# First full kernel for the embedding-gather, two-layer CIN and dense top tower, in raw Bass with hand-placed semaphores

A Trainium2 kernel in raw Bass, reviewed for correctness before it was run.

## The reference

~~~python
import numpy as np
import jax
import jax.numpy as jnp
def _softmax(x, axis=-1):
    return jax.nn.softmax(x, axis=axis)
def _gelu(x):
    return jax.nn.gelu(x, approximate=True)
def _silu(x):
    return jax.nn.silu(x)
def _sigmoid(x):
    return jax.nn.sigmoid(x)
def _layernorm(x, axis=-1, eps=1e-05):
    m = jnp.mean(x, axis=axis, keepdims=True)
    v = jnp.var(x, axis=axis, keepdims=True)
    return (x - m) / jnp.sqrt(v + eps)
def _scatter_add(tgt, idx, src, axis=0):
    return tgt.at[idx].add(src)
def _segment_sum(src, seg, n):
    return jax.ops.segment_sum(src, seg, n)
kernel_name = 'mk_dlrm_tower_d1_rec_r8_656ded'
def setup_inputs(seed: int=0):
    np.random.seed(seed)
    _w = jnp.asarray
    def _rec_inputs():
        import jax
        import jax.numpy as jnp
        _tk = jax.random.key(seed)
        dense_ctx = jax.random.normal(jax.random.fold_in(_tk, 190), (512, 16), jnp.float32)
        ids = jnp.stack([jax.random.randint(jax.random.fold_in(_tk, 200 + f), (512,), 0, v, jnp.int32) for f, v in enumerate([1250, 125000, 12500, 125000, 1000, 125000, 1000, 12500, 12500, 1250, 1000, 1000, 1250, 1250, 125000, 1000, 125000, 1000, 125000, 1250, 125000, 12500, 1000, 1250, 12500, 12500])], axis=1)
        tbl_0 = 0.05 * jax.random.normal(jax.random.fold_in(_tk, 500 + 0), (1250, 32), jnp.float32)
        tbl_1 = 0.05 * jax.random.normal(jax.random.fold_in(_tk, 500 + 1), (125000, 32), jnp.float32)
        tbl_2 = 0.05 * jax.random.normal(jax.random.fold_in(_tk, 500 + 2), (12500, 32), jnp.float32)
        tbl_3 = 0.05 * jax.random.normal(jax.random.fold_in(_tk, 500 + 3), (125000, 32), jnp.float32)
        tbl_4 = 0.05 * jax.random.normal(jax.random.fold_in(_tk, 500 + 4), (1000, 32), jnp.float32)
        tbl_5 = 0.05 * jax.random.normal(jax.random.fold_in(_tk, 500 + 5), (125000, 32), jnp.float32)
        tbl_6 = 0.05 * jax.random.normal(jax.random.fold_in(_tk, 500 + 6), (1000, 32), jnp.float32)
        tbl_7 = 0.05 * jax.random.normal(jax.random.fold_in(_tk, 500 + 7), (12500, 32), jnp.float32)
        tbl_8 = 0.05 * jax.random.normal(jax.random.fold_in(_tk, 500 + 8), (12500, 32), jnp.float32)
        tbl_9 = 0.05 * jax.random.normal(jax.random.fold_in(_tk, 500 + 9), (1250, 32), jnp.float32)
        tbl_10 = 0.05 * jax.random.normal(jax.random.fold_in(_tk, 500 + 10), (1000, 32), jnp.float32)
        tbl_11 = 0.05 * jax.random.normal(jax.random.fold_in(_tk, 500 + 11), (1000, 32), jnp.float32)
        tbl_12 = 0.05 * jax.random.normal(jax.random.fold_in(_tk, 500 + 12), (1250, 32), jnp.float32)
        tbl_13 = 0.05 * jax.random.normal(jax.random.fold_in(_tk, 500 + 13), (1250, 32), jnp.float32)
        tbl_14 = 0.05 * jax.random.normal(jax.random.fold_in(_tk, 500 + 14), (125000, 32), jnp.float32)
        tbl_15 = 0.05 * jax.random.normal(jax.random.fold_in(_tk, 500 + 15), (1000, 32), jnp.float32)
        tbl_16 = 0.05 * jax.random.normal(jax.random.fold_in(_tk, 500 + 16), (125000, 32), jnp.float32)
        tbl_17 = 0.05 * jax.random.normal(jax.random.fold_in(_tk, 500 + 17), (1000, 32), jnp.float32)
        tbl_18 = 0.05 * jax.random.normal(jax.random.fold_in(_tk, 500 + 18), (125000, 32), jnp.float32)
        tbl_19 = 0.05 * jax.random.normal(jax.random.fold_in(_tk, 500 + 19), (1250, 32), jnp.float32)
        tbl_20 = 0.05 * jax.random.normal(jax.random.fold_in(_tk, 500 + 20), (125000, 32), jnp.float32)
        tbl_21 = 0.05 * jax.random.normal(jax.random.fold_in(_tk, 500 + 21), (12500, 32), jnp.float32)
        tbl_22 = 0.05 * jax.random.normal(jax.random.fold_in(_tk, 500 + 22), (1000, 32), jnp.float32)
        tbl_23 = 0.05 * jax.random.normal(jax.random.fold_in(_tk, 500 + 23), (1250, 32), jnp.float32)
        tbl_24 = 0.05 * jax.random.normal(jax.random.fold_in(_tk, 500 + 24), (12500, 32), jnp.float32)
        tbl_25 = 0.05 * jax.random.normal(jax.random.fold_in(_tk, 500 + 25), (12500, 32), jnp.float32)
        _rk = jax.random.fold_in(_tk, 7)
        W_top1 = 0.0606339 * jax.random.normal(jax.random.fold_in(_tk, 801), (272, 512), jnp.float32)
        W_top2 = 0.0441942 * jax.random.normal(jax.random.fold_in(_tk, 802), (512, 256), jnp.float32)
        W_top3 = 0.0625 * jax.random.normal(jax.random.fold_in(_tk, 803), (256, 1), jnp.float32)
        b_top1 = jnp.zeros((512,), jnp.float32)
        b_top2 = jnp.zeros((256,), jnp.float32)
        return (dense_ctx, ids, tbl_0, tbl_1, tbl_2, tbl_3, tbl_4, tbl_5, tbl_6, tbl_7, tbl_8, tbl_9, tbl_10, tbl_11, tbl_12, tbl_13, tbl_14, tbl_15, tbl_16, tbl_17, tbl_18, tbl_19, tbl_20, tbl_21, tbl_22, tbl_23, tbl_24, tbl_25, W_top1, b_top1, W_top2, b_top2, W_top3)
    dense_ctx, ids, tbl_0, tbl_1, tbl_2, tbl_3, tbl_4, tbl_5, tbl_6, tbl_7, tbl_8, tbl_9, tbl_10, tbl_11, tbl_12, tbl_13, tbl_14, tbl_15, tbl_16, tbl_17, tbl_18, tbl_19, tbl_20, tbl_21, tbl_22, tbl_23, tbl_24, tbl_25, W_top1, b_top1, W_top2, b_top2, W_top3 = _rec_inputs()
    def _L0_rec_setup():
        import jax, jax.numpy as jnp
        import numpy as np
        M_FIELDS = 26
        H1 = 128
        H2 = 128
        BATCH = 256
        EMB_K = 32
        def _cin_layer(x_prev, x0, W, b):
            return jnp.einsum('bik,bjk,hij->bhk', x_prev, x0, W) + b[None, :, None]
        key = jax.random.key(seed)
        k0, k1, k2, k3, k4 = jax.random.split(key, 5)
        inputs = jax.random.normal(k0, (BATCH, M_FIELDS, EMB_K), dtype=jnp.float32)
        W1 = jax.random.normal(k1, (H1, M_FIELDS, M_FIELDS), dtype=jnp.float32) * 0.05
        b1 = jax.random.normal(k2, (H1,), dtype=jnp.float32) * 0.05
        W2 = jax.random.normal(k3, (H2, H1, M_FIELDS), dtype=jnp.float32) * 0.05
        b2 = jax.random.normal(k4, (H2,), dtype=jnp.float32) * 0.05
        return {'inputs': inputs, 'W1': W1, 'b1': b1, 'W2': W2, 'b2': b2}
    _L0_rec_all = _L0_rec_setup()
    _L0_rec_in = {k: v for k, v in _L0_rec_all.items() if k in ('W1', 'b1', 'W2', 'b2')}
    del _L0_rec_all
    return {'dense_ctx': dense_ctx, 'ids': ids, 'tbl_0': tbl_0, 'tbl_1': tbl_1, 'tbl_2': tbl_2, 'tbl_3': tbl_3, 'tbl_4': tbl_4, 'tbl_5': tbl_5, 'tbl_6': tbl_6, 'tbl_7': tbl_7, 'tbl_8': tbl_8, 'tbl_9': tbl_9, 'tbl_10': tbl_10, 'tbl_11': tbl_11, 'tbl_12': tbl_12, 'tbl_13': tbl_13, 'tbl_14': tbl_14, 'tbl_15': tbl_15, 'tbl_16': tbl_16, 'tbl_17': tbl_17, 'tbl_18': tbl_18, 'tbl_19': tbl_19, 'tbl_20': tbl_20, 'tbl_21': tbl_21, 'tbl_22': tbl_22, 'tbl_23': tbl_23, 'tbl_24': tbl_24, 'tbl_25': tbl_25, 'W_top1': W_top1, 'b_top1': b_top1, 'W_top2': W_top2, 'b_top2': b_top2, 'W_top3': W_top3, 'L0_rec_W1': _L0_rec_in['W1'], 'L0_rec_b1': _L0_rec_in['b1'], 'L0_rec_W2': _L0_rec_in['W2'], 'L0_rec_b2': _L0_rec_in['b2']}
def reference(dense_ctx, ids, tbl_0, tbl_1, tbl_2, tbl_3, tbl_4, tbl_5, tbl_6, tbl_7, tbl_8, tbl_9, tbl_10, tbl_11, tbl_12, tbl_13, tbl_14, tbl_15, tbl_16, tbl_17, tbl_18, tbl_19, tbl_20, tbl_21, tbl_22, tbl_23, tbl_24, tbl_25, W_top1, b_top1, W_top2, b_top2, W_top3, L0_rec_W1, L0_rec_b1, L0_rec_W2, L0_rec_b2):
    import jax
    import jax.numpy as jnp
    def _L0_rec_ref(inputs, W1, b1, W2, b2):
        import jax, jax.numpy as jnp
        import numpy as np
        M_FIELDS = 26
        H1 = 128
        H2 = 128
        BATCH = 256
        EMB_K = 32
        def _cin_layer(x_prev, x0, W, b):
            return jnp.einsum('bik,bjk,hij->bhk', x_prev, x0, W) + b[None, :, None]
        x1 = _cin_layer(inputs, inputs, W1, b1)
        x2 = _cin_layer(x1, inputs, W2, b2)
        res = jnp.concatenate([x1, x2], axis=1)
        return jnp.sum(res, axis=-1)
    e = jnp.stack([tbl_0[ids[:, 0]], tbl_1[ids[:, 1]], tbl_2[ids[:, 2]], tbl_3[ids[:, 3]], tbl_4[ids[:, 4]], tbl_5[ids[:, 5]], tbl_6[ids[:, 6]], tbl_7[ids[:, 7]], tbl_8[ids[:, 8]], tbl_9[ids[:, 9]], tbl_10[ids[:, 10]], tbl_11[ids[:, 11]], tbl_12[ids[:, 12]], tbl_13[ids[:, 13]], tbl_14[ids[:, 14]], tbl_15[ids[:, 15]], tbl_16[ids[:, 16]], tbl_17[ids[:, 17]], tbl_18[ids[:, 18]], tbl_19[ids[:, 19]], tbl_20[ids[:, 20]], tbl_21[ids[:, 21]], tbl_22[ids[:, 22]], tbl_23[ids[:, 23]], tbl_24[ids[:, 24]], tbl_25[ids[:, 25]]], axis=1)
    z = _L0_rec_ref(e, L0_rec_W1, L0_rec_b1, L0_rec_W2, L0_rec_b2)
    z = z.reshape(z.shape[0], -1)
    h = jnp.concatenate([z, dense_ctx], axis=1)
    h = jnp.maximum(h @ W_top1 + b_top1, 0.0)
    h = jnp.maximum(h @ W_top2 + b_top2, 0.0)
    y = h @ W_top3
    return y
_drawn_inputs = setup_inputs
def setup_inputs(seed=0):
    import zlib
    import numpy as np
    out = dict(_drawn_inputs(seed))
    spreads = {'b_top1': (0.0, 0.8), 'b_top2': (0.0, 0.8)}
    factors = {'tbl_0': 8.0,
     'tbl_1': 8.0,
     'tbl_2': 8.0,
     'tbl_3': 8.0,
     'tbl_4': 8.0,
     'tbl_5': 8.0,
     'tbl_6': 8.0,
     'tbl_7': 8.0,
     'tbl_8': 8.0,
     'tbl_9': 8.0,
     'tbl_10': 8.0,
     'tbl_11': 8.0,
     'tbl_12': 8.0,
     'tbl_13': 8.0,
     'tbl_14': 8.0,
     'tbl_15': 8.0,
     'tbl_16': 8.0,
     'tbl_17': 8.0,
     'tbl_18': 8.0,
     'tbl_19': 8.0,
     'tbl_20': 8.0,
     'tbl_21': 7.699,
     'tbl_22': 8.0,
     'tbl_23': 8.0,
     'tbl_24': 8.0,
     'tbl_25': 8.0,
     'L0_rec_W1': 7.937,
     'L0_rec_W2': 4.169,
     'dense_ctx': 5.189}
    for name, (base, spread) in spreads.items():
        noise = np.random.default_rng([zlib.crc32(name.encode()), seed]).standard_normal(out[name].shape)
        drawn = base * np.exp(spread * noise) if base else spread * noise
        out[name] = jnp.asarray(drawn.astype(out[name].dtype))
    for name, factor in factors.items():
        out[name] = (out[name] * factor).astype(out[name].dtype)
    return out
~~~

## The kernel

A first version; none has passed the check yet.

The kernel gathers 26 embeddings per sample, forms the 351 unordered field products, and sums them over the embedding dimension against a block-diagonal copy of the embeddings. One set of matmuls thus yields all pair sums and triple sums. The first CIN layer's weights are symmetrised and folded into the second layer's weights once at the start, with a row of ones carrying `b1`. Each tile of 128 samples then needs only accumulating matmuls for `z`, followed by the three-layer top. Four engines run their own loops over four tiles, ordered by counting semaphores with initial credits.

~~~python
import concourse.bass as bass
from concourse import mybir
from contextlib import ExitStack
BATCH = 512
FIELDS = 26
EMB = 32
H = 128
DENSE = 16
TOP1, TOP2 = 512, 256
P = 128
TILES = BATCH // P
GROUPS = P // EMB
SLOTS = P // GROUPS
COLS = FIELDS + 1
BD_W = GROUPS * COLS
PER_BANK = 4
BANKS = 4
RUNS = SLOTS // PER_BANK
PAIR_J = [range(0, 15), range(15, 21), range(21, 26)]
PAIR_TILES = len(PAIR_J)
FIRST = [sum(j + 1 for j in range(js[0])) for js in PAIR_J]
COUNT = [sum(j + 1 for j in js) for js in PAIR_J]
ROWS = [COUNT[0] + 1, COUNT[1], COUNT[2]]
ONE_ROW = COUNT[0]
START = [0, ROWS[0], ROWS[0] + ROWS[1]]
ALL_ROWS = sum(ROWS)
L_CHUNK = 4
L_CHUNKS = -(-FIELDS // L_CHUNK)
BT1_AT = 0
BT2_AT = BT1_AT + TOP1 // P
WT3_AT = BT2_AT + TOP2 // P
B1_AT = WT3_AT + TOP2 // P
B2_AT = B1_AT + 1
VECS = B2_AT + 1
def row_of(t, j):
    return START[t] + j * (j + 1) // 2 - FIRST[t]
def build(nc, ids, tables, dense, w1, b1, w2, b2, wt1, bt1, wt2, bt2, wt3, out):
    fp32, int32 = mybir.dt.float32, mybir.dt.int32
    ALU = mybir.AluOpType
    ACT = mybir.ActivationFunctionType
    ctx = ExitStack()
    with ctx:
        def sb(name, shape, dt=fp32):
            return ctx.enter_context(nc.sbuf_tensor(name, shape, dt))
        def sem(name):
            return ctx.enter_context(nc.semaphore(name))
        idx = sb("idx", [P, TILES * FIELDS], int32)
        w1_sb = sb("w1_sb", [H, FIELDS, FIELDS])
        w2_sb = sb("w2_sb", [H, H, FIELDS])
        vec_sb = sb("vec_sb", [VECS, P])
        dense_sb = sb("dense_sb", [P, TILES, DENSE])
        wt1_sb = sb("wt1_sb", [H, 2, TOP1])
        wt1d_sb = sb("wt1d_sb", [DENSE, TOP1])
        wt2_sb = sb("wt2_sb", [P, TOP1 // P, TOP2])
        ident = sb("ident", [P, P])
        w1s = sb("w1s", [H, ALL_ROWS])
        w1p = sb("w1p", [P, PAIR_TILES, H])
        w2t = sb("w2t", [H, FIELDS, H])
        fold = sb("fold", [P, PAIR_TILES, FIELDS, H])
        b2x = sb("b2x", [H, 1])
        dense_t = sb("dense_t", [DENSE, BATCH])
        vec_t = sb("vec_t", [P, VECS])
        bt1_sb, bt2_sb = vec_t[:, BT1_AT:BT2_AT], vec_t[:, BT2_AT:WT3_AT]
        wt3_sb, b1_sb, b2_sb = vec_t[:, WT3_AT:B1_AT], vec_t[:, B1_AT:B2_AT], vec_t[:, B2_AT:VECS]
        emb = sb("emb", [P, TILES * FIELDS * EMB])
        emb_t = sb("emb_t", [P, FIELDS, SLOTS])
        pairs = sb("pairs", [P, ALL_ROWS, SLOTS])
        diag = sb("diag", [P, SLOTS, GROUPS, COLS])
        triples = sb("triples", [P, PAIR_TILES, COLS, P])
        z_sb = sb("z_sb", [H, 2, P])
        h1_sb = sb("h1_sb", [P, TOP1 // P, P])
        h2_sb = sb("h2_sb", [P, TOP2 // P, P])
        y_sb = sb("y_sb", [1, BATCH])
        tri_ps = ctx.enter_context(nc.psum_tensor("tri_ps", [P, BANKS, 512], fp32))
        z_ps = ctx.enter_context(nc.psum_tensor("z_ps", [P, 512], fp32))
        h1_ps = ctx.enter_context(nc.psum_tensor("h1_ps", [P, 512], fp32))
        h2_ps = ctx.enter_context(nc.psum_tensor("h2_ps", [P, 512], fp32))
        y_ps = ctx.enter_context(nc.psum_tensor("y_ps", [P, 512], fp32))
        ids_in = sem("ids_in")
        w1_in = sem("w1_in")
        w2_in = sem("w2_in")
        top_in = sem("top_in")
        dense_in = sem("dense_in")
        vecs_in = sem("vecs_in")
        emb_in = [sem(f"emb_in{f}") for f in range(FIELDS)]
        ident_made = sem("ident_made")
        cleared = sem("cleared")
        halved = sem("halved")
        w1s_made = sem("w1s_made")
        b1_put = sem("b1_put")
        trans_ps = sem("trans_ps")
        trans_used = sem("trans_used")
        fold_ps = sem("fold_ps")
        fold_used = sem("fold_used")
        emb_ready = sem("emb_ready")
        diag_ready = sem("diag_ready")
        pairs_ready = sem("pairs_ready")
        tri_ready = sem("tri_ready")
        tri_used = sem("tri_used")
        z_ready, z_used = sem("z_ready"), sem("z_used")
        h1_ready, h1_used = sem("h1_ready"), sem("h1_used")
        h2_ready, h2_used = sem("h2_ready"), sem("h2_used")
        y_ready, y_used = sem("y_ready"), sem("y_used")
        y_out = sem("y_out")
        TRANS = L_CHUNKS + 2
        VECS_AT = 3 * P
        FOLDS = PAIR_TILES * L_CHUNKS
        block = ctx.enter_context(nc.Block())
        @block.sync
        def _(sp):
            sp.dma_start(idx[:].rearrange("p (t f) -> p t f", f=FIELDS),
                         ids.rearrange("(t p) f -> p t f", p=P)).then_inc(ids_in, 16)
            sp.dma_start(w2_sb[:], w2).then_inc(w2_in, 16)
            sp.dma_start(wt2_sb[:], wt2.rearrange("(c p) n -> p c n", p=P)).then_inc(top_in, 16)
            sp.dma_start(wt1_sb[:], wt1[0:2 * H, :].rearrange("(c p) n -> p c n", p=H)).then_inc(top_in, 16)
            sp.dma_start(wt1d_sb[:], wt1[2 * H:2 * H + DENSE, :]).then_inc(top_in, 16)
            sp.wait_ge(y_used, TILES)
            sp.dma_start(out.rearrange("b x -> x b"), y_sb[:]).then_inc(y_out, 16)
            sp.wait_ge(y_out, 16)
        @block.gpsimd
        def _(pool):
            nc.gpsimd.memset(ident[:], 0.0).then_inc(ident_made, 1)
            pool.wait_ge(ident_made, 1)
            nc.gpsimd.affine_select(out=ident[:], in_=ident[:], compare_op=ALU.not_equal, fill=1.0, base=0,
                                    pattern=[[-1, P]], channel_multiplier=1).then_inc(ident_made, 1)
            pool.wait_ge(ids_in, 16)
            for t in range(TILES):
                for f in range(FIELDS):
                    if t:
                        pool.wait_ge(emb_in[f], 16 * t)
                    col = (t * FIELDS + f) * EMB
                    i = t * FIELDS + f
                    nc.gpsimd.indirect_dma_start(
                        out=emb[:, col:col + EMB], out_offset=None, in_=tables[f],
                        in_offset=bass.IndirectOffsetOnAxis(ap=idx[:, i:i + 1], axis=0)).then_inc(emb_in[f], 16)
        @block.vector
        def _(dve):
            nc.vector.memset(diag[:], 0.0).then_inc(cleared, 1)
            nc.vector.memset(pairs[:, ONE_ROW, :], 1.0).then_inc(cleared, 1)
            dve.wait_ge(cleared, 2)
            for g in range(GROUPS):
                nc.vector.memset(diag[EMB * g:EMB * (g + 1), :, g, FIELDS:COLS], 1.0).then_inc(cleared, 1)
            dve.wait_ge(w1_in, 16)
            d = w1_sb[:].rearrange("h i j -> h (i j)")[:, 0:FIELDS * FIELDS:FIELDS + 1]
            nc.vector.tensor_scalar(d, d, 0.5, None, ALU.mult).then_inc(halved, 1)
            dve.wait_ge(halved, 1)
            for t, js in enumerate(PAIR_J):
                for j in js:
                    at = row_of(t, j)
                    last = nc.vector.tensor_tensor(w1s[:, at:at + j + 1], w1_sb[:, 0:j + 1, j],
                                                   w1_sb[:, j, 0:j + 1], ALU.add)
            last.then_inc(w1s_made, 1)
            with dve.Fori(0, TILES) as n:
                for f in range(FIELDS):
                    dve.wait_ge(emb_in[f], n * 16 + 16)
                nc.vector.transpose(emb_t[:].rearrange("p f s -> p (f s)"),
                                    emb[:, bass.ds(n * (FIELDS * EMB), FIELDS * EMB)]).then_inc(emb_ready, 1)
                dve.wait_ge(emb_ready, n + 1)
                for t, js in enumerate(PAIR_J):
                    dve.wait_ge(tri_ready, n * (RUNS * PAIR_TILES) + RUNS * (t + 1))
                    for j in js:
                        at = row_of(t, j)
                        last = nc.vector.tensor_tensor(
                            pairs[:, at:at + j + 1, :], emb_t[:, 0:j + 1, :],
                            emb_t[:, j:j + 1, :].broadcast_to([P, j + 1, SLOTS]), ALU.mult)
                    last.then_inc(pairs_ready, 1)
                    if t == 0:
                        dve.wait_ge(tri_ready, n * (RUNS * PAIR_TILES) + RUNS * PAIR_TILES)
                        for g in range(GROUPS):
                            rows = slice(EMB * g, EMB * (g + 1))
                            last = nc.vector.tensor_copy(diag[rows, :, g, 0:FIELDS],
                                                         emb_t[rows, :, :].rearrange("p f s -> p s f"))
                        last.then_inc(diag_ready, 1)
        @block.tensor
        def _(pe):
            def transposed(c, parts):
                if c >= BANKS:
                    pe.wait_ge(trans_used, c - BANKS + 1)
                for o, src in parts:
                    rows, cols = src.shape[1], src.shape[0]
                    last = nc.tensor.transpose(tri_ps[0:rows, c % BANKS, o:o + cols], src, ident[0:cols, 0:cols])
                last.then_inc(trans_ps, 1)
            pe.wait_ge(ident_made, 2)
            pe.wait_ge(w2_in, 16)
            for c in range(L_CHUNKS):
                ls = range(c * L_CHUNK, min(FIELDS, (c + 1) * L_CHUNK))
                parts = [((l - ls[0]) * H, w2_sb[:, :, l]) for l in ls]
                if c == L_CHUNKS - 1:
                    pe.wait_ge(vecs_in, 80)
                    parts.append((VECS_AT, vec_sb[:]))
                transposed(c, parts)
            pe.wait_ge(dense_in, 16)
            transposed(L_CHUNKS, [(t * P, dense_sb[:, t, :]) for t in range(TILES)])
            pe.wait_ge(w1s_made, 1)
            pe.wait_ge(b1_put, 3)
            transposed(L_CHUNKS + 1, [(t * H, w1s[:, START[t]:START[t] + ROWS[t]]) for t in range(PAIR_TILES)])
            for c in range(FOLDS):
                t, lc = c // L_CHUNKS, c % L_CHUNKS
                ls = slice(lc * L_CHUNK, min(FIELDS, (lc + 1) * L_CHUNK))
                pe.wait_ge(trans_used, min(TRANS, TRANS + c - BANKS + 1) if c < BANKS else TRANS)
                if c >= BANKS:
                    pe.wait_ge(fold_used, c - BANKS + 1)
                bank = (TRANS + c) % BANKS
                n_cols = (ls.stop - ls.start) * H
                nc.tensor.matmul(tri_ps[0:ROWS[t], bank, 0:n_cols], w1s[:, START[t]:START[t] + ROWS[t]],
                                 w2t[:, ls, :], start=True, stop=True).then_inc(fold_ps, 1)
            pe.wait_ge(fold_used, FOLDS)
            pe.wait_ge(top_in, 48)
            pe.sem_inc(tri_ready, RUNS * PAIR_TILES)
            with pe.Fori(0, TILES) as n:
                for t in range(PAIR_TILES):
                    pe.wait_ge(pairs_ready, n * PAIR_TILES + (t + 1))
                    if t == 0:
                        pe.wait_ge(diag_ready, n + 1)
                    for r in range(RUNS):
                        run = t * RUNS + r
                        pe.wait_ge(tri_used, n * (RUNS * PAIR_TILES) + run + 1)
                        for q in range(PER_BANK):
                            s = r * PER_BANK + q
                            last = nc.tensor.matmul(
                                tri_ps[0:ROWS[t], run % BANKS, q * BD_W:(q + 1) * BD_W],
                                pairs[:, START[t]:START[t] + ROWS[t], s],
                                diag[:, s, :, :].rearrange("p g l -> p (g l)"), start=True, stop=True)
                        last.then_inc(tri_ready, 1)
                for t in range(PAIR_TILES):
                    pe.wait_ge(tri_used, n * (RUNS * PAIR_TILES) + BANKS + RUNS * (t + 1))
                    for l in range(FIELDS):
                        nc.tensor.matmul(z_ps[:, P:2 * P], fold[0:ROWS[t], t, l, :], triples[0:ROWS[t], t, l, :],
                                         start=(t == 0 and l == 0), stop=(t == PAIR_TILES - 1 and l == FIELDS - 1))
                for t in range(PAIR_TILES):
                    last = nc.tensor.matmul(z_ps[:, 0:P], w1p[0:ROWS[t], t, :], triples[0:ROWS[t], t, FIELDS, :],
                                            start=(t == 0), stop=(t == PAIR_TILES - 1))
                last.then_inc(z_ready, 1)
                pe.wait_ge(z_used, n + 1)
                for m in range(TOP1 // P):
                    cols = slice(m * P, (m + 1) * P)
                    nc.tensor.matmul(h1_ps[:, cols], wt1d_sb[:, cols], dense_t[:, bass.ds(n * P, P)],
                                     start=True, stop=False)
                    for c in range(2):
                        last = nc.tensor.matmul(h1_ps[:, cols], wt1_sb[:, c, cols], z_sb[:, c, :],
                                                start=False, stop=(c == 1))
                last.then_inc(h1_ready, 1)
                pe.wait_ge(h1_used, n + 1)
                for m in range(TOP2 // P):
                    cols = slice(m * P, (m + 1) * P)
                    for c in range(TOP1 // P):
                        last = nc.tensor.matmul(h2_ps[:, cols], wt2_sb[:, c, cols], h1_sb[:, c, :],
                                                start=(c == 0), stop=(c == TOP1 // P - 1))
                last.then_inc(h2_ready, 1)
                pe.wait_ge(h2_used, n + 1)
                for c in range(TOP2 // P):
                    last = nc.tensor.matmul(y_ps[0:1, 0:P], wt3_sb[:, c:c + 1], h2_sb[:, c, :],
                                            start=(c == 0), stop=(c == TOP2 // P - 1))
                last.then_inc(y_ready, 1)
        @block.scalar
        def _(act):
            act.dma_start(w1_sb[:], w1).then_inc(w1_in, 16)
            for at, v in ((BT1_AT, bt1), (BT2_AT, bt2), (WT3_AT, wt3.rearrange("n o -> (n o)")), (B1_AT, b1), (B2_AT, b2)):
                rows = v.shape[0] // P
                act.dma_start(vec_sb[at:at + rows, :], v.rearrange("(c p) -> c p", p=P)).then_inc(vecs_in, 16)
            act.dma_start(dense_sb[:], dense.rearrange("(t p) d -> p t d", p=P)).then_inc(dense_in, 16)
            for c in range(L_CHUNKS):
                ls = slice(c * L_CHUNK, min(FIELDS, (c + 1) * L_CHUNK))
                act.wait_ge(trans_ps, c + 1)
                if c == L_CHUNKS - 1:
                    vecs = tri_ps[:, c % BANKS, VECS_AT:VECS_AT + VECS]
                    nc.scalar.copy(vec_t[:], vecs).then_inc(b1_put, 1)
                    nc.scalar.copy(w1s[:, ONE_ROW:ONE_ROW + 1], vecs[:, B1_AT:B2_AT]).then_inc(b1_put, 1)
                    nc.scalar.mul(b2x[:], vecs[:, B2_AT:VECS], float(EMB)).then_inc(b1_put, 1)
                nc.scalar.copy(w2t[:, ls, :].rearrange("p l h -> p (l h)"),
                               tri_ps[:, c % BANKS, 0:(ls.stop - ls.start) * H]).then_inc(trans_used, 1)
            c = L_CHUNKS
            act.wait_ge(trans_ps, c + 1)
            nc.scalar.copy(dense_t[:], tri_ps[0:DENSE, c % BANKS, 0:BATCH]).then_inc(trans_used, 1)
            c = L_CHUNKS + 1
            act.wait_ge(trans_ps, c + 1)
            for t in range(PAIR_TILES):
                last = nc.scalar.copy(w1p[0:ROWS[t], t, :], tri_ps[0:ROWS[t], c % BANKS, t * H:(t + 1) * H])
            last.then_inc(trans_used, 1)
            for c in range(FOLDS):
                t, lc = c // L_CHUNKS, c % L_CHUNKS
                ls = slice(lc * L_CHUNK, min(FIELDS, (lc + 1) * L_CHUNK))
                act.wait_ge(fold_ps, c + 1)
                nc.scalar.copy(fold[0:ROWS[t], t, ls, :].rearrange("p l h -> p (l h)"),
                               tri_ps[0:ROWS[t], (TRANS + c) % BANKS,
                                      0:(ls.stop - ls.start) * H]).then_inc(fold_used, 1)
            act.wait_ge(fold_used, FOLDS)
            act.wait_ge(b1_put, 3)
            act.sem_inc(tri_used, BANKS)
            with act.Fori(0, TILES) as n:
                for t in range(PAIR_TILES):
                    for r in range(RUNS):
                        run = t * RUNS + r
                        act.wait_ge(tri_ready, n * (RUNS * PAIR_TILES) + RUNS * PAIR_TILES + run + 1)
                        dst = triples[0:ROWS[t], t, :, :].rearrange("p l (g s) -> p s g l", g=GROUPS)
                        nc.scalar.copy(dst[:, r * PER_BANK:(r + 1) * PER_BANK, :, :],
                                       tri_ps[0:ROWS[t], run % BANKS, 0:PER_BANK * BD_W].rearrange(
                                           "p (s g l) -> p s g l", g=GROUPS, l=COLS)).then_inc(tri_used, 1)
                act.wait_ge(z_ready, n + 1)
                nc.scalar.copy(z_sb[:, 0, :], z_ps[:, 0:P])
                nc.scalar.activation(z_sb[:, 1, :], z_ps[:, P:2 * P], ACT.Identity,
                                     bias=b2x[:, 0:1]).then_inc(z_used, 1)
                act.wait_ge(h1_ready, n + 1)
                for m in range(TOP1 // P):
                    last = nc.scalar.activation(h1_sb[:, m, :], h1_ps[:, m * P:(m + 1) * P], ACT.Relu,
                                                bias=bt1_sb[:, m:m + 1])
                last.then_inc(h1_used, 1)
                act.wait_ge(h2_ready, n + 1)
                for m in range(TOP2 // P):
                    last = nc.scalar.activation(h2_sb[:, m, :], h2_ps[:, m * P:(m + 1) * P], ACT.Relu,
                                                bias=bt2_sb[:, m:m + 1])
                last.then_inc(h2_used, 1)
                act.wait_ge(y_ready, n + 1)
                nc.scalar.copy(y_sb[:, bass.ds(n * P, P)], y_ps[0:1, 0:P]).then_inc(y_used, 1)
def kernel(**inputs):
    import numpy as np
    import concourse.bacc as bacc
    from concourse.bass_utils import run_bass_kernel_spmd as run
    nc = bacc.Bacc("TRN2", target_bir_lowering=False, num_devices=1)
    arrays = {}
    def arg(name):
        a = np.ascontiguousarray(inputs[name])
        arrays["in_" + name] = a
        return nc.dram_tensor("in_" + name, a.shape, mybir.dt.from_np(a.dtype), kind="ExternalInput").ap()
    args = [arg("ids"), [arg(f"tbl_{f}") for f in range(FIELDS)]]
    args += [arg(name) for name in ("dense_ctx", "L0_rec_W1", "L0_rec_b1", "L0_rec_W2", "L0_rec_b2",
                                    "W_top1", "b_top1", "W_top2", "b_top2", "W_top3")]
    out = nc.dram_tensor("out_y", (BATCH, 1), mybir.dt.float32, kind="ExternalOutput").ap()
    build(nc, *args, out)
    r = run(nc, [arrays], core_ids=[0])
    return r.results[0]["out_y"]
~~~

## The check

The check is the build for the chip, then a run in the instruction-level simulator with its race detector on. The run must end, and the outputs must be finite and agree with the reference within bounds. The ways it can end:

A. it passes
B. a data race: two accesses to the same memory (SBUF, PSUM or DRAM) that nothing orders, a PSUM bank conflict among them
C. a semaphore race: a wait that different increments can meet, or an increment or clear that is not ordered with a wait and can change what the wait sees
D. deadlock or hang: instructions wait on each other for ever, whether the build finds the cycle, the simulator stops, or the run times out
E. NaN or inf turns up in an output or on the way
F. wrong values: finite, but they differ from the reference by more than the check allows
G. a read of memory that was never written or still holds another tile's data, or an access out of bounds
H. the build refuses the kernel: no space, an operand or instruction that the hardware rules do not allow, or a check of the builder such as low-precision accumulation
I. the chip stops the program with an error

## The review, before the run

**Algebra and layout.** `COUNT` is 120, 111, 120. `ROWS` is 121, 111, 120, `START` is 0, 121, 232, and `ALL_ROWS` is 352. `row_of` fills each range without gaps, and `ONE_ROW` = 120 belongs to no pair. Halving the stride-27 diagonal (26 elements) makes `W1[i,j]+W1[j,i]` right at i = j. The 32x32 block transpose gives `emb_t[32g+e, f, s]`, and `triples` stores column g*32+s, which matches the sample order of `dense_t`. The ones row yields 32*b1 in the pair sum and b1 times the sum of e_l in the triples. `b2x` is 32*b2. All safe.

**Space.** PSUM uses 4+1+1+1+1 = 8 banks. SBUF comes to about 209,400 bytes per partition. The Trainium skill's SBUF page leaves about 208 KiB (212,992 bytes) after the descriptor scratch, so it fits with roughly 3.5 KiB spare.

**Setup banks.**
- Transpose chunk c waits `trans_used >= c-3`.
- Folds 0 to 3 use banks 1, 2, 3, 0, last used by chunks 5 to 8. They wait for 6, 7, 8, 9, which is exact.
- Later folds wait `fold_used >= c-3`.
- `w1s` is ordered by `w1s_made` and by `b1_put` 3. `vecs_in` 80 is five DMAs and `top_in` 48 is three, each waited at its full sum.

**Loop credits.**
- `tri_used` starts at 4. Global run R needs run R-4 evacuated, which is 4+(R-4)+1 = R+1; the code waits `n*24+run+1`. Since 24 is a multiple of 4, banks stay aligned over trips.
- `tri_ready` starts at 24. DVE reuses pair tile t at `n*24+8(t+1)`, after the previous trip's reads of that tile. `diag` is reused at `n*24+24`.
- ACT waits `n*24+24+run+1`, the exact run.
- The `z` matmuls wait `n*24+4+8(t+1)`, so all eight copies of tile t are done.
- No cycle: DVE's trip-n waits need only PE's trip n-1, whose inputs DVE has already signalled.

**Reuse.** `triples` is rewritten only after ACT has passed `z_ready`. `z_ps`, `h1_ps` and `h2_ps` are guarded by their `_used` waits. `y_ps` has no direct PE wait on `y_used`. However, the next y matmul follows `h2_used` n+2, which ACT raises after its earlier y copy, so it is ordered.

**PSUM accumulation.** The two groups in `z_ps` share a bank but run one after the other, as do the column groups of `h1_ps` and `h2_ps`. The Trainium skill's PSUM page says a start clears bits over the whole bank but not data, so finished groups survive.

**Gathers.** There is one semaphore per field, and `pool.wait_ge(emb_in[f], 16 * t)` keeps one gather in flight on each. DVE's `n*16+16` therefore names one gather, and each tile has its own columns in `emb`.

**Uninitialised reads.** `diag` is zeroed, waited on, then given ones and copies. The four ones memsets are never waited on directly, but `diag_ready` comes from a later DVE instruction. `vec_sb` has all ten rows loaded. `triples` gets all 32 slots from eight runs of four.

**Same-engine hazards.** Read-after-write and overlapping writes have waits: `cleared`, `halved`, `emb_ready`, and `b1_put` before ACT reads its biases.

**Least trust.** The next trip's `nc.vector.transpose` overwrites `emb_t` with no wait after the last `tensor_tensor` that reads it. This is write-after-read on one in-order engine. The Trainium skill's Vector page reports stale data for read-after-write, and says the next op does not start until the pipe empties, so the order should hold. A strict detector could still object. Second, the fold matmul passes a three-dimensional `w2t[:, ls, :]` against a flat output. The element counts agree (512, or 256 in the last chunk), but a strict shape check would refuse it.

**Numerics.** Everything is fp32 with short sums, and the reassociation is harmless.

Chances: A 62%, B 12%, C 3%, D 3%, E 1%, F 4%, G 2%, H 12%, I 1%.

Forecast: A

## The result

The version failed with a data race.

~~~text
RaceCondition: Single-core race (core 0)
WRITE(emb_t) without proper synchronization with prior op READ(emb_t) which is DVE instruction #64, but this WRITE is only synchronized with DVE instructions through #34.
Prior Instruction I-582 : DVE TensorTensor out=[dt.float32@pairs_set+10432:[[11264, 128], [1, 832]]] in=[dt.float32@emb_t_set:[[832, 128], [1, 832]], dt.float32@emb_t_set+800:[[832, 128], [0, 26], [1, 32]]] op=AluOpType.mult  update:S[pairs_ready]++1
Current Instruction I-531 : DVE StreamTranspose out=[dt.float32@emb_t_set:[[832, 128], [1, 832]]] in=[dt.float32@emb_set:R[DVE_tmp_536][[3328, 128], [1, 832]]]  update:S[emb_ready]++1
~~~

## The repair

A later version passed the same check. Against the failing version:

~~~diff
--- before.py
+++ after.py
@@ -62,7 +62,7 @@
         vec_t = sb("vec_t", [P, VECS])
         bt1_sb, bt2_sb = vec_t[:, BT1_AT:BT2_AT], vec_t[:, BT2_AT:WT3_AT]
         wt3_sb, b1_sb, b2_sb = vec_t[:, WT3_AT:B1_AT], vec_t[:, B1_AT:B2_AT], vec_t[:, B2_AT:VECS]
-        emb = sb("emb", [P, TILES * FIELDS * EMB])
+        emb = sb("emb", [P, 2, FIELDS * EMB])
         emb_t = sb("emb_t", [P, FIELDS, SLOTS])
         pairs = sb("pairs", [P, ALL_ROWS, SLOTS])
         diag = sb("diag", [P, SLOTS, GROUPS, COLS])
@@ -125,21 +125,24 @@
                                     pattern=[[-1, P]], channel_multiplier=1).then_inc(ident_made, 1)
             pool.wait_ge(ids_in, 16)
             for t in range(TILES):
+                if t >= 2:
+                    pool.wait_ge(emb_ready, t - 1)
                 for f in range(FIELDS):
                     if t:
                         pool.wait_ge(emb_in[f], 16 * t)
-                    col = (t * FIELDS + f) * EMB
+                    col = f * EMB
                     i = t * FIELDS + f
                     nc.gpsimd.indirect_dma_start(
-                        out=emb[:, col:col + EMB], out_offset=None, in_=tables[f],
+                        out=emb[:, t % 2, col:col + EMB], out_offset=None, in_=tables[f],
                         in_offset=bass.IndirectOffsetOnAxis(ap=idx[:, i:i + 1], axis=0)).then_inc(emb_in[f], 16)
         @block.vector
         def _(dve):
             nc.vector.memset(diag[:], 0.0).then_inc(cleared, 1)
-            nc.vector.memset(pairs[:, ONE_ROW, :], 1.0).then_inc(cleared, 1)
-            dve.wait_ge(cleared, 2)
+            nc.vector.memset(pairs[:, ONE_ROW, :], 1.0).then_inc(pairs_ready, 1)
+            dve.wait_ge(cleared, 1)
             for g in range(GROUPS):
-                nc.vector.memset(diag[EMB * g:EMB * (g + 1), :, g, FIELDS:COLS], 1.0).then_inc(cleared, 1)
+                last = nc.vector.memset(diag[EMB * g:EMB * (g + 1), :, g, FIELDS:COLS], 1.0)
+            last.then_inc(diag_ready, 1)
             dve.wait_ge(w1_in, 16)
             d = w1_sb[:].rearrange("h i j -> h (i j)")[:, 0:FIELDS * FIELDS:FIELDS + 1]
             nc.vector.tensor_scalar(d, d, 0.5, None, ALU.mult).then_inc(halved, 1)
@@ -150,11 +153,13 @@
                     last = nc.vector.tensor_tensor(w1s[:, at:at + j + 1], w1_sb[:, 0:j + 1, j],
                                                    w1_sb[:, j, 0:j + 1], ALU.add)
             last.then_inc(w1s_made, 1)
-            with dve.Fori(0, TILES) as n:
+            def multiply_tile(n, half):
                 for f in range(FIELDS):
                     dve.wait_ge(emb_in[f], n * 16 + 16)
+                dve.wait_ge(pairs_ready, n * PAIR_TILES + 1)
+                dve.wait_ge(diag_ready, n + 1)
                 nc.vector.transpose(emb_t[:].rearrange("p f s -> p (f s)"),
-                                    emb[:, bass.ds(n * (FIELDS * EMB), FIELDS * EMB)]).then_inc(emb_ready, 1)
+                                    emb[:, half, :]).then_inc(emb_ready, 1)
                 dve.wait_ge(emb_ready, n + 1)
                 for t, js in enumerate(PAIR_J):
                     dve.wait_ge(tri_ready, n * (RUNS * PAIR_TILES) + RUNS * (t + 1))
@@ -171,6 +176,9 @@
                             last = nc.vector.tensor_copy(diag[rows, :, g, 0:FIELDS],
                                                          emb_t[rows, :, :].rearrange("p f s -> p s f"))
                         last.then_inc(diag_ready, 1)
+            with dve.Fori(0, TILES // 2) as pair:
+                for half in range(2):
+                    multiply_tile(pair * 2 + half, half)
         @block.tensor
         def _(pe):
             def transposed(c, parts):
@@ -209,9 +217,9 @@
             pe.sem_inc(tri_ready, RUNS * PAIR_TILES)
             with pe.Fori(0, TILES) as n:
                 for t in range(PAIR_TILES):
-                    pe.wait_ge(pairs_ready, n * PAIR_TILES + (t + 1))
+                    pe.wait_ge(pairs_ready, n * PAIR_TILES + (t + 2))
                     if t == 0:
-                        pe.wait_ge(diag_ready, n + 1)
+                        pe.wait_ge(diag_ready, n + 2)
                     for r in range(RUNS):
                         run = t * RUNS + r
                         pe.wait_ge(tri_used, n * (RUNS * PAIR_TILES) + run + 1)
~~~

## Which parts matter

Each of these was run through the same check:

- only the part of the repair at lines 65 to 65 (from `emb = sb("emb", [P, TILES * FIELDS * EMB])`) of the failing version: was refused by the build ("IndexError: slice (Some(0), Some(32), None) for dimension 1 is out of range [0, 2] for [128, 2, 832] /   line 329, in kernel: build(nc, *args, out) /   line 120, in build: @block.gpsimd")
- only the part of the repair at lines 131 to 134 (from `col = (t * FIELDS + f) * EMB`) of the failing version: was refused by the build ("IndexError: too many indices for AP: access pattern is 2-dimensional, but 3 were indexed /   line 329, in kernel: build(nc, *args, out) /   line 120, in build: @block.gpsimd")
- only the part of the repair at lines 139 to 142 (from `nc.vector.memset(pairs[:, ONE_ROW, :], 1.0).then_inc(cleared, 1)`) of the failing version: read memory that it had not written, or went out of bounds ("RuntimeError: Attempt to read data for sbuf tensor pairs (id: 24) accessed memory that's partially uninitialized")
- only the part of the repair at lines 153 to 157 (from `with dve.Fori(0, TILES) as n:`) of the failing version: deadlocked ("DeadlockException: Deadlock detected! / simulate(): machine quiescent with 6 timeline(s) still parked — deadlock: /   core 0 I-1000: parked on SemWait { wait: SyncWait { sync_type: semaphore, id: 144, ant_name: Some("tri_ready"), wait_mode: sem_ge_reg, wait_value: None, wait_reg: Some("Activation_tmp_997") }, receive_overhead_ns: 8 }")
- the repair without its part at lines 65 to 65 (from `emb = sb("emb", [P, TILES * FIELDS * EMB])`) of the failing version: was refused by the build ("IndexError: too many indices for AP: access pattern is 2-dimensional, but 3 were indexed /   line 337, in kernel: build(nc, *args, out) /   line 120, in build: @block.gpsimd")
- the repair without its part at lines 128 to 128 (from `for f in range(FIELDS):`) of the failing version: failed with a data race ("RaceCondition: Single-core race (core 0) / WRITE(emb) without proper synchronization with prior op READ(emb) which is DVE instruction #34, but this WRITE is only synchronized with DVE instructions through #0. The current op is SDMA packets on SWDGE queue 0 (qPoolDynamic) engines 0,1,2,3,4,5,6,7,8,9,10,11,12,13,14,15 (#52 on engine 0). / Prior Instruction I-541 : DVE StreamTranspose wait:S[diag_ready]>=R[DVE_tmp_538] out=[dt.float32@emb_t_set:[[832, 128], [1, 832]]] in=[dt.float32@emb_set:[[1664, 128], [1, 832]]]  update:S[emb_ready]++1")

## Why

**The fault.** `emb_t` has one buffer, rewritten on every trip by
`nc.vector.transpose(emb_t[:].rearrange("p f s -> p (f s)"),`.
The only waits before it in the loop body are `dve.wait_ge(emb_in[f], n * 16 + 16)`. They order the gathers into `emb` and say nothing about earlier reads of `emb_t`.

**Counting to the message.** Before its loop DVE issues two memsets, four ones memsets, one `tensor_scalar` and 26 weight adds, which makes 33.
- The transpose of trip n = 0 is #34.
- The 15 products of tile 0 are #35 to #49, and the four `diag` copies are #50 to #53.
- The 6 products of tile 1 are #54 to #59, and the 5 of tile 2 are #60 to #64.

So #64 is the product for j = 25 in the last pair tile. Its row is 232 + 325 - 231 = 326, and 326 * 32 = 10432 is the `pairs` offset printed. The offending write is the transpose of trip n = 1.

**Why only through #34.** `dve.wait_ge(emb_ready, n + 1)` in trip 0 gives DVE knowledge of #34. Its later `tri_ready` waits in that trip ask for 8, 24, 16 and 24. `pe.sem_inc(tri_ready, RUNS * PAIR_TILES)` supplies all 24, and PE had waited only on `w1s_made` (#33) from DVE. The `emb_in` waits of trip 1 come from Pool, which waits on nothing from DVE. Nothing newer than #34 reaches the transpose. The trips after that have the same gap.

**What removes it.** The repair puts `dve.wait_ge(pairs_ready, n * PAIR_TILES + 1)` before the transpose. The ones-row memset raises `pairs_ready` once and each trip raises it three times. At n = 1 the wait is for 4, and the fourth increment is on #64. The reported read is therefore complete before the write. This is a real ordering, not a silenced check.

**What goes with it.** Because the two memsets now raise `pairs_ready` and `diag_ready` once, PE must wait for `t + 2` and `n + 2`. The memset part alone left PE's waits one too low, and the run read `pairs` "partially uninitialized". `dve.wait_ge(diag_ready, n + 1)` covers the four copies that read `emb_t`. They come before #64 in DVE order, so by the count it adds nothing against the printed message; the repair without it was not run.

**What is separate.** The two-slot `emb`, the `half` index, the new column arithmetic and the split loop shrink a buffer that was never reused in the failing version. The IndexError runs show only that these lines need each other. `pool.wait_ge(emb_ready, t - 1)` is needed because slots are now reused: without it, a gather races with the transpose #34 that reads `emb`. None of this concerns `emb_t`.

The run with only lines 153 to 157 defines `multiply_tile`. It was not refused for `emb[:, half, :]` on a two-dimensional `emb`, so the body was evidently never called. In PE's loop the wait on `pairs_ready` precedes the matmuls that raise `tri_ready`, and ACT's first loop wait needs `tri_ready` 25. PE waits for DVE products that do not exist, and ACT waits for PE. That run says nothing about the new waits themselves.

**Not settled.** No run isolates the wait. By the counts, a one-line repair would be `dve.wait_ge(pairs_ready, n * PAIR_TILES)` before the transpose, with everything else kept (not run). Whether the failing version would then meet a later objection is also not shown.

## On a chip

The runs do not settle this; they show only the checker's objection. The Vector page that the review cites measures stale data for a same-engine read-after-write, not for this write-after-read. It says that the next op does not start until the pipe empties, but also that a next op which is not held starts earlier, so it gives no guarantee either way.

## The review in hindsight

The review found the exact place and called it the least trusted, then chose A with B at 12%. The step that went wrong is "so the order should hold". The description before it, "This is write-after-read on one in-order engine", was true, and the doubt after it, "A strict detector could still object", was right but given too little weight.

It judged that issue order and the pipe flush would probably count as ordering, although the check has a race detector on. The page it leaned on qualifies its statement: a next op that is not held starts earlier.

The code gave a hint as well, though only for read-after-write and overlapping writes. `dve.wait_ge(cleared, 2)`, `dve.wait_ge(halved, 1)` and `dve.wait_ge(emb_ready, n + 1)` are all waits of DVE on itself. The paragraph "Same-engine hazards" listed only read-after-write and overlapping writes; the write after a read came up only under "Least trust".

Counting the DVE instructions and following each wait back would have shown that nothing newer than the first transpose orders the second. The credit of 24 on `tri_ready` makes trip 0's waits carry no news of the products.

The semaphore counts and the gather ordering it called safe drew no objection up to the reported race; this run does not show the later trips.

## What to carry to other kernels

In hand-synchronised kernels, list write-after-read pairs on one engine as well as read-after-write, above all where a loop's next trip rewrites a single buffer. Here the race detector refused a read and a later write of the same buffer with no wait between them, although both were on the one in-order Vector queue. For each such pair, find the wait and the increment that meets it; an increment handed out as an initial credit carries no news of work done inside the loop. When a setup instruction is added as a producer on a counting semaphore, check every consumer's threshold: one that is meant for a later increment must rise by the same amount.
